# A change to a kernel

A Trainium2 kernel in raw Bass. Each change is traced through the code before it is run; then its result is given, and at the end why.

## The inputs

From the reference program:

~~~python
kernel_name = 'mk_macaron_d1_jaxref_r8_69a1c3'
~~~

The reference program's inputs, by name, type and shape:

~~~text
L0_attn_x: float32 [4, 1024, 128]
L0_attn_Wq: float32 [128, 128]
L0_attn_bq: float32 [128]
L0_attn_Wk: float32 [128, 128]
L0_attn_bk: float32 [128]
L0_attn_Wv: float32 [128, 128]
L0_attn_bv: float32 [128]
L0_attn_Wq2: float32 [128, 128]
L0_attn_bq2: float32 [128]
L0_attn_Wk2: float32 [128, 128]
L0_attn_bk2: float32 [128]
L0_attn_Wv2: float32 [128, 128]
L0_attn_bv2: float32 [128]
L0_attn_Wo: float32 [128, 128]
L0_attn_bo: float32 [128]
L0_attn_gamma: float32 [128]
L0_attn_beta: float32 [128]
L0_ffn_gate_w: float32 [8, 128]
L0_ffn_w1: float32 [8, 128, 512]
L0_ffn_b1: float32 [8, 512]
L0_ffn_w2: float32 [8, 512, 128]
L0_ffn_b2: float32 [8, 128]
~~~

## The kernel

This version passes the check below.

~~~python
from contextlib import ExitStack
import concourse.bass as bass
from concourse import mybir
P = 128
B, L, D = 4, 1024, 128
E, F, TOPK = 8, 512, 2
H, DH = 16, 8
J = L // P
NC = TOPK * J
FC = F // P
NT = (L * TOPK - E) // P + E
SLOTS = NT * P
NTP = NT + 2
XS = 16.0
EPS_FFN, EPS_ATTN_OUT, EPS_QK = 1e-5, 1e-3, 1e-6
ALU = mybir.AluOpType
ACT = mybir.ActivationFunctionType
AX = mybir.AxisListType.X
F32, F16, I32 = mybir.dt.float32, mybir.dt.float16, mybir.dt.int32
U32, U8 = mybir.dt.uint32, mybir.dt.uint8
HALF = 2
RMAX = bass.bass_isa.ReduceOp.max
def macaron(nc, A_x, Wq, bq, Wk, bk, Wv, bv, Wq2, bq2, Wk2, bk2, Wv2, bv2, Wo, bo, gamma, beta,
            gate_w, w1, b1, w2, b2, out):
    with ExitStack() as ctx:
        def sb(name, shape, dt=F32):
            return ctx.enter_context(nc.sbuf_tensor(name, shape, dt))
        def ps(name, shape, dt=F32):
            return ctx.enter_context(nc.psum_tensor(name, shape, dt))
        def sem(name):
            return ctx.enter_context(nc.semaphore(name))
        s_x_in = sem("x_in")
        s_w1_in = sem("w1_in")
        s_w2_in = sem("w2_in")
        s_b1_in = sem("b1_in")
        s_b2_in = sem("b2_in")
        s_gate_in = sem("gate_in")
        s_wqkv_in = sem("wqkv_in")
        s_wqkv2_in = sem("wqkv2_in")
        s_wo_in = sem("wo_in")
        s_bcol_in = sem("bcol_in")
        s_brow_in = sem("brow_in")
        s_zero_set = sem("zero_set")
        s_xs_zeroed = sem("xs_zeroed")
        s_consts = sem("consts")
        s_dve_order = sem("dve_order")
        s_absmax = sem("absmax")
        s_absmax_all = sem("absmax_all")
        s_scales = sem("scales")
        s_w1_hi = sem("w1_hi")
        s_w2_hi = sem("w2_hi")
        s_w1_lo = sem("w1_lo")
        s_w2_lo = sem("w2_lo")
        s_b1_hi = sem("b1_hi")
        s_b1_lo = sem("b1_lo")
        s_sel16 = sem("sel16")
        s_b2_zero = sem("b2_zero")
        s_gate_ps = sem("gate_ps")
        s_gate_sb = sem("gate_sb")
        s_wT_ps = sem("wT_ps")
        s_wT_sb = sem("wT_sb")
        s_wf_ps = sem("wf_ps")
        s_wf_sb = sem("wf_sb")
        s_bf_ps = sem("bf_ps")
        s_bf_sb = sem("bf_sb")
        s_ln_stats = sem("ln_stats")
        s_xn = sem("xn")
        s_xhi = sem("xhi")
        s_xs_rows = sem("xs_rows")
        s_xnT_ps = sem("xnT_ps")
        s_xnT_sb = sem("xnT_sb")
        s_logits = sem("logits")
        s_zs = sem("zs")
        s_ez = sem("ez")
        s_e2 = sem("e2")
        s_z2 = sem("z2")
        s_tile_counts = sem("tile_counts")
        s_prefix = sem("prefix")
        s_eids = sem("eids")
        s_gates = sem("gates")
        s_gT_ps = sem("gT_ps")
        s_gT_sb = sem("gT_sb")
        s_b2_ps = sem("b2_ps")
        s_b2_added = sem("b2_added")
        s_pos = sem("pos")
        s_xT_ps = sem("xT_ps")
        s_xT_sb = sem("xT_sb")
        s_h_ps = sem("h_ps")
        s_h_hi = sem("h_hi")
        s_h_lo = sem("h_lo")
        s_y_ps = sem("y_ps")
        s_y_sb = sem("y_sb")
        s_y_stored = sem("y_stored")
        s_gathered = sem("gathered")
        s_comb = sem("comb")
        s_xa = sem("xa")
        s_xaT_ps = sem("xaT_ps")
        s_xaT_sb = sem("xaT_sb")
        s_v_ps = sem("v_ps")
        s_v_sb = sem("v_sb")
        s_q_ps = sem("q_ps")
        s_k_ps = sem("k_ps")
        s_zq = sem("zq")
        s_zk = sem("zk")
        s_eq = sem("eq")
        s_ek = sem("ek")
        s_fq = sem("fq")
        s_fk = sem("fk")
        s_s_ps = sem("s_ps")
        s_s_sb = sem("s_sb")
        s_o_ps = sem("o_ps")
        s_o_sb = sem("o_sb")
        s_oT_ps = sem("oT_ps")
        s_oT_sb = sem("oT_sb")
        s_wo_ps = sem("wo_ps")
        s_yn = sem("yn")
        s_x2 = sem("x2")
        s_out_stored = sem("out_stored")
        scattered = [sem(f"scattered{b}") for b in range(B)]
        slots_in = [[sem(f"slots_in{i}{k}") for k in "abc"] for i in range(2)]
        xs_dram = [nc.dram_tensor(f"xs_dram{b}", [SLOTS, 2 * D], F16).ap() for b in range(B)]
        y_dram = [nc.dram_tensor(f"y_dram{b}", [SLOTS, D], F32).ap() for b in range(B)]
        x = sb("x", [P, B * J, D])
        w1_bytes = sb("w1_bytes", [P, E * 2 * F * HALF], U8)
        w2_bytes = sb("w2_bytes", [P, E * 2 * F * HALF], U8)
        w1s, w2s = w1_bytes[:].bitcast(F16), w2_bytes[:].bitcast(F16)
        wraw = sb("wraw", [P, E * F])
        wraw2 = sb("wraw2", [P, E * F])
        b1raw = sb("b1raw", [40, F])
        b1s = sb("b1s", [P, F], F16)
        b1h = sb("b1h", [40, F], F16)
        sel_bytes = sb("sel_bytes", [P, E * P * HALF], U8)
        sel = sel_bytes[:].bitcast(F16)
        b2bd = sb("b2bd", [P, J * D])
        gate_sb = sb("gate_sb", [E, D])
        gateT = sb("gateT", [P, E])
        wq_sb = sb("wq_sb", [P, 3, D])
        wqT = sb("wqT", [P, 3, D])
        wq2_sb = sb("wq2_sb", [P, 3, D])
        wf = sb("wf", [P, 3, D])
        wo_sb = sb("wo_sb", [P, D])
        bcol = sb("bcol", [P, 4])
        brow = sb("brow", [P, 5, D])
        bfold = sb("bfold", [P, 2, D])
        bvcol = sb("bvcol", [P, 1])
        amax = sb("amax", [P, 4])
        amax_all = sb("amax_all", [P, 4])
        scl = sb("scl", [P, 8])
        ident = sb("ident", [P, P])
        ident16 = sb("ident16", [P, P], F16)
        tri = sb("tri", [P, P])
        ones = sb("ones", [P, P])
        headmask = sb("headmask", [P, P])
        rev = sb("rev", [P, E])
        thr = sb("thr", [P, J])
        tnum = sb("tnum", [P, NTP])
        keep = sb("keep", [P, B * E * NC])
        z0 = sb("z0", [P, 64])
        st = sb("st", [P, B * J, 6])
        lnw = sb("lnw", [P, 8, B * J])
        lni = sb("lni", [P, B * J], I32)
        xn = sb("xn", [P, 2, J, D])
        xnT = sb("xnT", [P, L])
        xs = sb("xs", [P, B * J, 2 * D], F16)
        zl = sb("zl", [P, 4, B * J, E])
        small = sb("small", [P, 8, B * J])
        masks = sb("masks", [P, B, E, NC])
        incl = sb("incl", [P, B, E, NC])
        mpos = sb("mpos", [P, B, E, NC])
        cnt = sb("cnt", [P, 6, B, E])
        cmp = sb("cmp", [P, B, E, J])
        cmpt = sb("cmpt", [1, B, NTP, E])
        eidf = sb("eidf", [1, B, NTP])
        eidw = sb("eidw", [1, B, NT])
        eids = sb("eids", [1, 2 * B * NT], I32)
        posf = sb("posf", [P, 3, B, NC], I32)
        posr = sb("posr", [P, B, NC])
        rows = sb("rows", [P, 2 * B, NC], I32)
        g12 = sb("g12", [P, 2 * B, NC])
        gT = sb("gT", [P, 2, P])
        xsort = [sb(f"xsort{i}", [P, NT, 2 * D], F16) for i in range(2)]
        xT = sb("xT", [P, 2, 2 * P], F16)
        hh = sb("hh", [P, 2, F], F16)
        hl = sb("hl", [P, 2, F], F16)
        yall = sb("yall", [P, NT, D])
        yg = wraw2[:, 0:NC * D].rearrange("p (c d) -> p c d", c=NC)
        qk = wraw2[:, NC * D:].rearrange("p (i j d) -> p i j d", i=2, j=J)
        xaT, vT = wraw[:, 0:L], wraw[:, L:2 * L]
        tmp = wraw[:, 2 * L:].rearrange("p (i j d) -> p i j d", i=2, j=J)
        sbd = sb("sbd", [P, P])
        qks = sb("qks", [P, J, H])
        rq = sb("rq", [P, J, H])
        LB = [ps(f"LB{i}", [P, 512]) for i in range(4)]
        xTp = ps("xTp", [P, 1024], F16)
        hp = [ps(f"hp{i}", [P, 512]) for i in range(2)]
        yp = ps("yp", [P, 512])
        def xb(b):
            return x[:, b * J:(b + 1) * J, :]
        def lb3(i):
            return LB[i][:, :].rearrange("p (j d) -> p j d", j=4)
        PLAN = [("R", 0, [0, 1, 2, 3]), ("C", 0), ("C", 1), ("C", 2), ("M", 0), ("M", 1), ("R", 1, [0, 1]),
                ("C", 3), ("C", 4), ("M", 2), ("M", 3), ("R", 1, [2, 3]), ("C", 5), ("F", 0), ("C", 6),
                ("F", 1), ("C", 7), ("F", 2), ("F", 3)]
        SPLIT = [(0, 5), (5, 13), (13, NT)]
        def r_index(f, bs):
            return 0 if f == 0 else 1 + bs[0] // 2
        def stats_count(kind, f, bs):
            n = 0
            for job in PLAN:
                if job[0] == "R":
                    n += 1
                    if kind == "R" and (f, bs) == job[1:]:
                        return n
                if job[0] == "M":
                    if kind == "M" and f == job[1]:
                        return n + 1 + bs
                    n += 2
        def steps(engine, first, two_steps, step):
            first()
            step(0, 0)
            with engine.Fori(1, NT - 3, 2) as t:
                two_steps(t)
            two_steps(NT - 2)
        def beyond(t):
            return isinstance(t, int) and t >= NT
        block = ctx.enter_context(nc.Block())
        @block.sync
        def _(sp):
            for b in range(B):
                sp.dma_start(xb(b), A_x[b].rearrange("(p j) h -> p j h", j=J)).then_inc(s_x_in, 16)
            sp.dma_start(gate_sb[:], gate_w).then_inc(s_gate_in, 16)
            sp.dma_start(wraw[:].rearrange("p (e f) -> p e f", e=E), w1.rearrange("e p f -> p e f")).then_inc(s_w1_in, 16)
            for r in (0, 32):
                sp.dma_start(b1raw[r:r + E, :], b1).then_inc(s_b1_in, 16)
            sp.dma_start(wraw2[:].rearrange("p (e c d) -> p e c d", e=E, c=FC),
                         w2.rearrange("e (c p) d -> p e c d", p=P)).then_inc(s_w2_in, 16)
            def load_slots(i):
                sp.wait_ge(scattered[i % B], 16 * NC * (i // B + 1))
                if i >= 2:
                    sp.wait_ge(s_xT_ps, NT * (i - 1))
                else:
                    sp.wait_ge(s_xs_zeroed, 16 * B)
                src = xs_dram[i % B].rearrange("(p t) c -> p t c", t=NT)
                for (lo, hi), landed in zip(SPLIT, slots_in[i % 2]):
                    sp.dma_start(xsort[i % 2][:, lo:hi, :], src[:, lo:hi, :]).then_inc(landed, 16)
            def store_slots(i):
                dst = y_dram[i % B].rearrange("(p t) c -> p t c", t=NT)
                for lo, hi in SPLIT:
                    sp.wait_ge(s_y_sb, NT * i + hi)
                    sp.dma_start(dst[:, lo:hi, :], yall[:, lo:hi, :]).then_inc(s_y_stored, 16)
            load_slots(0)
            load_slots(1)
            for i in range(2 * B):
                store_slots(i)
                if i + 2 < 2 * B:
                    load_slots(i + 2)
            for b in range(B):
                sp.wait_ge(s_comb, B + b + 1)
                sp.dma_start(out[b].rearrange("(p j) h -> p j h", j=J), xb(b)).then_inc(s_out_stored, 16)
            sp.wait_ge(s_out_stored, 16 * B)
        @block.gpsimd
        def _(pool):
            g = nc.gpsimd
            n = 0
            def order(ins):
                nonlocal n
                n += 1
                ins.then_inc(s_consts, 1)
                pool.wait_ge(s_consts, n)
            order(g.memset(ones[:], 1.0))
            order(g.affine_select(ident[:], ones[:], [[-1, P]], ALU.is_equal, 0.0, base=0, channel_multiplier=1))
            order(g.affine_select(tri[:], ones[:], [[1, P]], ALU.is_gt, 0.0, base=0, channel_multiplier=-1))
            hm = headmask[:].rearrange("p (h e) -> p h e", e=DH)
            order(g.affine_select(hm, ones[:].rearrange("p (h e) -> p h e", e=DH), [[-DH, H], [0, DH]], ALU.is_ge, 0.0,
                                  base=0, channel_multiplier=1))
            order(g.affine_select(hm, hm, [[DH, H], [0, DH]], ALU.is_ge, 0.0, base=DH - 1, channel_multiplier=-1))
            order(g.iota(rev[:], [[-1, E]], base=E, channel_multiplier=0, allow_small_or_imprecise_dtypes=True))
            order(g.iota(thr[:], [[P, J]], base=0, channel_multiplier=0, allow_small_or_imprecise_dtypes=True))
            order(g.iota(tnum[:], [[1, NTP]], base=0, channel_multiplier=0, allow_small_or_imprecise_dtypes=True))
            order(g.memset(keep[:], 1.0))
            order(g.memset(keep[:].rearrange("p (g c) -> p g c", c=NC)[:, :, 0:1], 0.0))
            pool.wait_ge(s_zero_set, 1)
            for b in range(B):
                pool.dma_start(xs_dram[b].rearrange("(p t) c -> p t c", t=NT), xsort[0][:]).then_inc(s_xs_zeroed, 16)
            pool.wait_ge(s_b2_zero, 1)
            for r in range(2):
                for j in range(J):
                    k = r * 64 + j * E
                    pool.dma_start(b2bd[k:k + E, j * D:(j + 1) * D], b2).then_inc(s_b2_in, 16)
            pool.wait_ge(s_absmax, 1)
            g.partition_all_reduce(amax_all[:, 0:2], amax[:, 0:2], P, RMAX).then_inc(s_absmax_all, 1)
            pool.wait_ge(s_absmax, 2)
            g.partition_all_reduce(amax_all[:, 2:3], amax[:, 2:3], P, RMAX).then_inc(s_absmax_all, 1)
            def scatter(i):
                b = i % B
                pool.wait_ge(s_pos, i + 1)
                pool.wait_ge(s_xs_rows, i + 1)
                if i == 0:
                    pool.wait_ge(s_xs_zeroed, 16 * B)
                for c in range(NC):
                    g.indirect_dma_start(
                        out=xs_dram[b], out_offset=bass.IndirectOffsetOnAxis(ap=rows[:, i, c:c + 1], axis=0),
                        in_=xs[:, b * J + c % J, :], in_offset=None).then_inc(scattered[b], 16)
            def gather(i):
                b = i % B
                pool.wait_ge(s_y_stored, 16 * len(SPLIT) * (i + 1))
                if i:
                    pool.wait_ge(s_comb, i)
                for c in range(NC):
                    g.indirect_dma_start(
                        out=yg[:, c, :], out_offset=None, in_=y_dram[b],
                        in_offset=bass.IndirectOffsetOnAxis(ap=rows[:, i, c:c + 1], axis=0)).then_inc(s_gathered, 16)
            for i in range(B):
                scatter(i)
            gather(0)
            gather(1)
            scatter(4)
            scatter(5)
            gather(2)
            gather(3)
            scatter(6)
            scatter(7)
            for i in range(B, 2 * B):
                gather(i)
        @block.tensor
        def _(pe):
            mm, tr = nc.tensor.matmul, nc.tensor.transpose
            def setup():
                pe.wait_ge(s_consts, 10)
                pe.wait_ge(s_gate_in, 16)
                tr(LB[0][:, 0:E], gate_sb[:], ident[0:E, 0:E]).then_inc(s_gate_ps, 1)
            def fold():
                pe.wait_ge(s_wqkv_in, 16 * 3)
                for i in range(3):
                    last = tr(LB[1][:, i * D:(i + 1) * D], wq_sb[:, i, :], ident[:])
                last.then_inc(s_wT_ps, 1)
                pe.wait_ge(s_wT_sb, 1)
                pe.wait_ge(s_wqkv2_in, 16 * 3)
                for i in range(3):
                    last = mm(LB[1][:, i * D:(i + 1) * D], wqT[:, i, :], wq2_sb[:, i, :], start=True, stop=True)
                last.then_inc(s_wf_ps, 1)
            def fold_biases():
                pe.wait_ge(s_bcol_in, 16 * 4)
                for i in range(2):
                    mm(LB[3][:, i * D:(i + 1) * D], bcol[:, i:i + 1].broadcast_to([P, P]), wq2_sb[:, i, :], start=True, stop=True)
                mm(LB[3][:, 2 * D:2 * D + 1], wq2_sb[:, 2, :], bcol[:, 2:3], start=True, stop=True).then_inc(s_bf_ps, 1)
            def route(f, bs):
                for b in bs:
                    i = f * B + b
                    pe.wait_ge(s_xn, i + 1)
                    if i:
                        pe.wait_ge(s_xnT_sb, i)
                    if i == 0:
                        pe.wait_ge(s_gate_sb, 1)
                    if i == 1:
                        pe.wait_ge(s_wf_sb, 1)
                    if b == bs[0] and f:
                        pe.wait_ge(s_x2, bs[-1] + 1)
                    for j in range(J):
                        last = tr(LB[j // 4][:, (j % 4) * P:(j % 4 + 1) * P], xn[:, b % 2, j, :], ident[:])
                    last.then_inc(s_xnT_ps, 1)
                    pe.wait_ge(s_xnT_sb, i + 1)
                    for j in range(J):
                        last = mm(LB[2][:, (b * J + j) * E:(b * J + j + 1) * E], xnT[:, j * P:(j + 1) * P], gateT[:],
                                  start=True, stop=True)
                    last.then_inc(s_logits, 1)
                    if i == 0:
                        fold()
                q = r_index(f, bs)
                pe.wait_ge(s_tile_counts, q + 1)
                for k, lhs in enumerate((tri, ones)):
                    for b in bs:
                        last = mm(LB[3][:, (k * B + b) * E:(k * B + b + 1) * E], lhs[:], incl[:, b, :, NC - 1],
                                  start=True, stop=True)
                last.then_inc(s_prefix, 1)
                pe.wait_ge(s_gates, q + 1)
                pe.wait_ge(s_eids, q + 1)
                for h in range(len(bs) // 2):
                    b = bs[2 * h]
                    last = tr(LB[3][:, h * P:(h + 1) * P], zl[:, 3, b * J:(b + 2) * J, :].rearrange("p j e -> p (j e)"), ident[:])
                last.then_inc(s_gT_ps, 1)
                pe.wait_ge(s_gT_sb, q + 1)
                if f == 0:
                    pe.wait_ge(s_b2_in, 16 * 2 * J)
                for b in bs:
                    h, r = (b - bs[0]) // 2, 64 * (b % 2)
                    if b != bs[0]:
                        pe.wait_ge(s_b2_added, f * B + b)
                    for k in range(2):
                        last = mm(LB[k][:], gT[r:r + 64, h, :], b2bd[r:r + 64, k * 512:(k + 1) * 512], start=True, stop=True)
                    last.then_inc(s_b2_ps, 1)
                if f == 0:
                    fold_biases()
            def ffn(i):
                g0 = i * NT
                slots = xsort[i % 2][:].rearrange("p t c -> p (t c)")
                def experts(t):
                    word = pe.value_load(eids[0:1, bass.ds(t + g0, 1)])
                    return [pe.snap(w % E) for w in (word, word // E, word // (E * E))]
                def slot_rows(t):
                    return [slots[:, bass.ds(t * (2 * D) + k * D, D)] for k in range(2)]
                def weights(table, e):
                    pick = sel_bytes[:, bass.ds(e * (P * HALF), P * HALF)].bitcast(F16)
                    return pick, [[table[:, bass.ds(e * (2 * F * HALF) + (part * F + c * P) * HALF, P * HALF)].bitcast(F16)
                                   for part in range(2)] for c in range(FC)]
                def address(aps, stationary):
                    for ap in aps:
                        pe.lower_ap(ap, for_matmul_weights=stationary)
                def turn(t, src):
                    for k in range(2):
                        last = tr(xTp[:, k * P:(k + 1) * P], src[k], ident16[:])
                    last.then_inc(s_xT_ps, 1)
                def up(t, p, pick, w, src):
                    pe.wait_ge(s_xT_sb, t + (g0 + 1))
                    hi, lo = xT[:, p, 0:P], xT[:, p, P:2 * P]
                    for c, (wh, wl) in enumerate(w):
                        o = hp[p][:, c * P:(c + 1) * P]
                        mm(o, b1s[:, c * P:(c + 1) * P], pick, start=True, stop=False)
                        mm(o, wh, hi, start=False, stop=False)
                        mm(o, wh, lo, start=False, stop=False)
                        last = mm(o, wl, hi, start=False, stop=True)
                        if c == 0 and not beyond(t + 1):
                            turn(t + 1, src)
                    last.then_inc(s_h_ps, 1)
                def down(t, p, w):
                    pe.wait_ge(s_h_lo, t + (g0 + 1))
                    if not (isinstance(t, int) and t + g0 == 0):
                        pe.wait_ge(s_y_sb, t + g0)
                    for c, (wh, wl) in enumerate(w):
                        h1, h2 = hh[:, p, c * P:(c + 1) * P], hl[:, p, c * P:(c + 1) * P]
                        mm(yp[:, 0:D], h1, wh, start=(c == 0), stop=False)
                        mm(yp[:, 0:D], h1, wl, start=False, stop=False)
                        last = mm(yp[:, 0:D], h2, wh, start=False, stop=(c == FC - 1))
                    last.then_inc(s_y_ps, 1)
                def one_step(t, p, e_now, e_next):
                    if not beyond(t + 1):
                        pick, w1e = weights(w1_bytes, e_next)
                        address([part for chunk in w1e for part in chunk], True)
                        address([pick], False)
                    src = slot_rows(t + 2) if not beyond(t + 2) else []
                    address(src, True)
                    if not beyond(t + 1):
                        up(t + 1, 1 - p, pick, w1e, src)
                    _, w2e = weights(w2_bytes, e_now)
                    address([part for chunk in w2e for part in chunk], False)
                    down(t, p, w2e)
                def step(t, p):
                    e = experts(t)
                    one_step(t, p, e[0], e[1])
                def two_steps(t):
                    e = experts(t)
                    one_step(t, 1, e[0], e[1])
                    one_step(t + 1, 0, e[1], e[2])
                def first():
                    pe.wait_ge(s_eids, 1 if i < B else (2 if i < 6 else 3))
                    if i == 0:
                        pe.wait_ge(s_w1_hi, 1)
                        pe.wait_ge(s_w1_lo, 1)
                        pe.wait_ge(s_b1_lo, 1)
                        pe.wait_ge(s_sel16, 1)
                    for landed in slots_in[i % 2]:
                        pe.wait_ge(landed, 16 * (i // 2 + 1))
                    turn(0, slot_rows(0))
                    up(0, 0, *weights(w1_bytes, experts(0)[0]), slot_rows(1))
                    if i == 0:
                        pe.wait_ge(s_w2_hi, 1)
                        pe.wait_ge(s_w2_lo, 1)
                steps(pe, first, two_steps, step)
            def attend(b):
                pe.wait_ge(s_xa, b + 1)
                for j in range(J):
                    last = tr(LB[j // 4][:, (j % 4) * P:(j % 4 + 1) * P], tmp[:, 0, j, :], ident[:])
                last.then_inc(s_xaT_ps, 1)
                pe.wait_ge(s_xaT_sb, b + 1)
                for k in range(2):
                    last = mm(LB[k][:], wf[:, 2, :], xaT[:, k * 512:(k + 1) * 512], start=True, stop=True)
                last.then_inc(s_v_ps, 1)
                for j in range(J):
                    last = mm(LB[2 + j // 4][:, (j % 4) * D:(j % 4 + 1) * D], xaT[:, j * P:(j + 1) * P], wf[:, 1, :],
                              start=True, stop=True)
                last.then_inc(s_k_ps, 1)
                pe.wait_ge(s_v_sb, b + 1)
                for j in range(J):
                    last = mm(LB[j // 4][:, (j % 4) * D:(j % 4 + 1) * D], xaT[:, j * P:(j + 1) * P], wf[:, 0, :],
                              start=True, stop=True)
                last.then_inc(s_q_ps, 1)
                pe.wait_ge(s_zk, b + 1)
                pe.wait_ge(s_fq, b + 1)
                pe.wait_ge(s_fk, b + 1)
                for j in range(J):
                    last = mm(LB[2][:, 0:P], qk[:, 1, j, :], qk[:, 0, j, :], start=(j == 0), stop=(j == J - 1))
                last.then_inc(s_s_ps, 1)
                pe.wait_ge(s_s_sb, b + 1)
                for j in range(J):
                    last = mm(LB[j // 4][:, (j % 4) * D:(j % 4 + 1) * D], vT[:, j * P:(j + 1) * P], sbd[:], start=True, stop=True)
                last.then_inc(s_o_ps, 1)
                pe.wait_ge(s_o_sb, b + 1)
                for j in range(J):
                    last = tr(LB[j // 4][:, (j % 4) * P:(j % 4 + 1) * P], tmp[:, 1, j, :], ident[:])
                last.then_inc(s_oT_ps, 1)
                pe.wait_ge(s_oT_sb, b + 1)
                for j in range(J):
                    last = mm(LB[2 + j // 4][:, (j % 4) * D:(j % 4 + 1) * D], xaT[:, j * P:(j + 1) * P], wo_sb[:], start=True, stop=True)
                last.then_inc(s_wo_ps, 1)
            setup()
            for job in PLAN:
                if job[0] == "R":
                    route(job[1], job[2])
                elif job[0] == "C":
                    ffn(job[1])
                elif job[0] == "M":
                    if job[1] == 0:
                        pe.wait_ge(s_wf_sb, 1)
                        pe.wait_ge(s_bf_sb, 1)
                        pe.wait_ge(s_wo_in, 16)
                        pe.wait_ge(s_b2_added, B)
                    attend(job[1])
        @block.scalar
        def _(act):
            a = nc.scalar.activation
            def setup():
                for i, w in enumerate((Wq, Wk, Wv)):
                    act.dma_start(wq_sb[:, i, :], w).then_inc(s_wqkv_in, 16)
                for i, w in enumerate((Wq2, Wk2, Wv2)):
                    act.dma_start(wq2_sb[:, i, :], w).then_inc(s_wqkv2_in, 16)
                act.dma_start(wo_sb[:], Wo).then_inc(s_wo_in, 16)
                for i, v in enumerate((bq, bk, bv, bv2)):
                    act.dma_start(bcol[:, i:i + 1], v.rearrange("(p a) -> p a", a=1)).then_inc(s_bcol_in, 16)
                for i, v in enumerate((bq2, bk2, bo, gamma, beta)):
                    act.dma_start(brow[:, i, :], v.rearrange("(a d) -> a d", a=1).broadcast_to([P, D])).then_inc(s_brow_in, 16)
                act.wait_ge(s_gate_ps, 1)
                a(gateT[:], LB[0][:, 0:E], ACT.Copy).then_inc(s_gate_sb, 1)
            def fold():
                act.wait_ge(s_wT_ps, 1)
                a(wqT[:].rearrange("p i d -> p (i d)"), LB[1][:, 0:3 * D], ACT.Copy).then_inc(s_wT_sb, 1)
                act.wait_ge(s_wf_ps, 1)
                a(wf[:].rearrange("p i d -> p (i d)"), LB[1][:, 0:3 * D], ACT.Copy).then_inc(s_wf_sb, 1)
            def split_weights():
                act.wait_ge(s_scales, 1)
                act.wait_ge(s_w1_in, 16)
                a(w1s.rearrange("p (e k f) -> p e k f", e=E, k=2)[:, :, 0, :], wraw[:].rearrange("p (e f) -> p e f", e=E),
                  ACT.Copy, scale=scl[:, 0:1]).then_inc(s_w1_hi, 1)
                act.wait_ge(s_b1_in, 32)
                a(b1s[0:E, :], b1raw[0:E, :], ACT.Copy, scale=scl[0:E, 2:3])
                a(b1h[32:40, :], b1raw[32:40, :], ACT.Copy, scale=scl[32:40, 2:3]).then_inc(s_b1_hi, 1)
                act.wait_ge(s_scales, 2)
                act.wait_ge(s_w2_in, 16)
                a(w2s.rearrange("p (e k f) -> p e k f", e=E, k=2)[:, :, 0, :], wraw2[:].rearrange("p (e f) -> p e f", e=E),
                  ACT.Copy, scale=scl[:, 1:2]).then_inc(s_w2_hi, 1)
            def normalise(dst, src, lo, last_sem):
                for j in range(J):
                    last = a(dst[:, j, :], src[:, j, :], ACT.Identity, scale=lnw[:, 5, lo + j:lo + j + 1],
                             bias=lnw[:, 6, lo + j:lo + j + 1])
                last.then_inc(last_sem, 1)
            def evacuate(dst, banks, sem):
                for k in range(2):
                    last = a(dst[:, k * 512:(k + 1) * 512], LB[banks + k][:], ACT.Copy)
                last.then_inc(sem, 1)
            def route(f, bs):
                q = r_index(f, bs)
                act.wait_ge(s_ln_stats, stats_count("R", f, bs))
                for b in bs:
                    i = f * B + b
                    if i >= 2:
                        act.wait_ge(s_xnT_ps, i - 1)
                        act.wait_ge(s_xs_rows, i - 1)
                    normalise(xn[:, b % 2], xb(b), b * J, s_xn)
                    act.wait_ge(s_xn, i + 1)
                    if f:
                        act.wait_ge(scattered[b], 16 * NC)
                    a(xs[:, b * J:(b + 1) * J, 0:D], xn[:, b % 2], ACT.Copy, scale=XS).then_inc(s_xhi, 1)
                    act.wait_ge(s_xnT_ps, i + 1)
                    if i:
                        act.wait_ge(s_logits, i)
                    evacuate(xnT, 0, s_xnT_sb)
                    if i == 0:
                        fold()
                if f == 0:
                    split_weights()
                act.wait_ge(s_zs, q + 1)
                lo, hi = bs[0] * J, (bs[-1] + 1) * J
                a(zl[:, 1, lo:hi, :], zl[:, 0, lo:hi, :], ACT.Exp).then_inc(s_ez, 1)
                act.wait_ge(s_z2, q + 1)
                a(small[:, 3, lo:hi], small[:, 2, lo:hi], ACT.Exp).then_inc(s_e2, 1)
                act.wait_ge(s_gT_ps, q + 1)
                n = len(bs) // 2 * P
                a(gT[:].rearrange("p h t -> p (h t)")[:, 0:n], LB[3][:, 0:n], ACT.Copy).then_inc(s_gT_sb, 1)
            def ffn(i):
                g0 = i * NT
                results = yall[:].rearrange("p t c -> p (t c)")
                def high(t, p):
                    act.wait_ge(s_h_ps, t + (g0 + 1))
                    a(hh[:, p, :], hp[p][:], ACT.Relu).then_inc(s_h_hi, 1)
                def result(t):
                    act.wait_ge(s_y_ps, t + (g0 + 1))
                    if isinstance(t, int) and t == 0 and i:
                        act.wait_ge(s_y_stored, 16 * len(SPLIT) * i)
                    a(results[:, bass.ds(t * D, D)], yp[:, 0:D], ACT.Copy).then_inc(s_y_sb, 1)
                def step(t, p):
                    if not beyond(t + 1):
                        high(t + 1, 1 - p)
                    result(t)
                def two_steps(t):
                    step(t, 1)
                    step(t + 1, 0)
                steps(act, lambda: high(0, 0), two_steps, step)
            def attend(b):
                act.wait_ge(s_ln_stats, stats_count("M", b, 0))
                normalise(tmp[:, 0], xb(b), b * J, s_xa)
                act.wait_ge(s_xaT_ps, b + 1)
                evacuate(xaT, 0, s_xaT_sb)
                act.wait_ge(s_v_ps, b + 1)
                if b == 0:
                    act.wait_ge(s_bf_sb, 1)
                for k in range(2):
                    last = a(vT[:, k * 512:(k + 1) * 512], LB[k][:], ACT.Identity, bias=bvcol[:])
                last.then_inc(s_v_sb, 1)
                act.wait_ge(s_zk, b + 1)
                a(xn[:, 1], xn[:, 1], ACT.Exp).then_inc(s_ek, 1)
                act.wait_ge(s_zq, b + 1)
                a(xn[:, 0], xn[:, 0], ACT.Exp).then_inc(s_eq, 1)
                act.wait_ge(s_oT_ps, b + 1)
                evacuate(xaT, 0, s_oT_sb)
                act.wait_ge(s_ln_stats, stats_count("M", b, 1))
                normalise(tmp[:, 1], qk[:, 0], b * J, s_yn)
            setup()
            for job in PLAN:
                if job[0] == "R":
                    route(job[1], job[2])
                elif job[0] == "C":
                    ffn(job[1])
                elif job[0] == "M":
                    attend(job[1])
        @block.vector
        def _(dve):
            v = nc.vector
            n = 0
            def link(ins):
                nonlocal n
                n += 1
                ins.then_inc(s_dve_order, 1)
                dve.wait_ge(s_dve_order, n)
            def setup():
                v.memset(xsort[0][:].rearrange("p t c -> p (t c)").bitcast(U32), 0).then_inc(s_zero_set, 1)
                v.memset(b2bd[:], 0.0).then_inc(s_b2_zero, 1)
                link(v.memset(b1s[:].bitcast(U32), 0))
                v.memset(amax[:], 0.0)
                dve.wait_ge(s_consts, 10)
                link(v.tensor_copy(ident16[:], ident[:]))
                v.tensor_tensor(sel.rearrange("p (e t) -> p e t", e=E), ident16[:, 0:E].unsqueeze(2).broadcast_to([P, E, P]),
                                ident16[:, 32:32 + E].unsqueeze(2).broadcast_to([P, E, P]), ALU.add).then_inc(s_sel16, 1)
            def weight_scales():
                dve.wait_ge(s_w1_in, 16)
                v.tensor_reduce(amax[:, 0:1], wraw[:], AX, ALU.max, apply_absolute_value=True)
                dve.wait_ge(s_b1_in, 32)
                v.tensor_reduce(amax[0:E, 1:2], b1raw[0:E, :], AX, ALU.max, apply_absolute_value=True).then_inc(s_absmax, 1)
                dve.wait_ge(s_absmax_all, 1)
                link(v.scalar_tensor_tensor(scl[:, 4:5], amax_all[:, 0:1], float(D), amax_all[:, 1:2], ALU.mult, ALU.max))
                power(4, 0, 2.0 ** 8)
                v.tensor_scalar(scl[:, 2:3], scl[:, 0:1], XS, None, ALU.mult).then_inc(s_scales, 1)
            def power(src, dst, by):
                link(v.tensor_scalar(scl[:, src:src + 1], scl[:, src:src + 1], 1e-30, 1e30, ALU.max, ALU.min))
                bits = scl[:].bitcast(U32)
                link(v.tensor_scalar(bits[:, src:src + 1], bits[:, src:src + 1], 0x7F800000, 0x7F800000,
                                     ALU.bitwise_and, ALU.bitwise_xor))
                link(v.tensor_scalar(scl[:, dst:dst + 1], scl[:, src:src + 1], by, None, ALU.mult))
            def weight_lows():
                dve.wait_ge(s_w1_hi, 1)
                w = w1s.rearrange("p (e k f) -> p e k f", e=E, k=2)
                raw = wraw[:].rearrange("p (e f) -> p e f", e=E)
                v.scalar_tensor_tensor(w[:, :, 1, :], raw, scl[:, 0:1], w[:, :, 0, :], ALU.mult, ALU.subtract).then_inc(s_w1_lo, 1)
                dve.wait_ge(s_b1_hi, 1)
                v.scalar_tensor_tensor(b1s[32:40, :], b1raw[32:40, :], scl[32:40, 2:3], b1h[32:40, :], ALU.mult,
                                       ALU.subtract).then_inc(s_b1_lo, 1)
                dve.wait_ge(s_w2_in, 16)
                v.tensor_reduce(amax[:, 2:3], wraw2[:], AX, ALU.max, apply_absolute_value=True).then_inc(s_absmax, 1)
                dve.wait_ge(s_absmax_all, 2)
                link(v.tensor_copy(scl[:, 5:6], amax_all[:, 2:3]))
                power(5, 1, 2.0 ** 12)
                link(v.tensor_tensor(scl[:, 6:7], scl[:, 1:2], scl[:, 2:3], ALU.mult))
                link(v.reciprocal(scl[:, 3:4], scl[:, 6:7]))
                v.tensor_scalar(scl[:, 3:4], scl[:, 3:4], 0.5, None, ALU.mult).then_inc(s_scales, 1)
                dve.wait_ge(s_w2_hi, 1)
                w = w2s.rearrange("p (e k f) -> p e k f", e=E, k=2)
                raw = wraw2[:].rearrange("p (e f) -> p e f", e=E)
                v.scalar_tensor_tensor(w[:, :, 1, :], raw, scl[:, 1:2], w[:, :, 0, :], ALU.mult, ALU.subtract).then_inc(s_w2_lo, 1)
            def statistics(src, lo, m, eps):
                for j in range(m):
                    last = v.bn_stats(st[:, lo + j, :], src[:, j, :])
                link(last)
                W = [lnw[:, k, lo:lo + m] for k in range(8)]
                me, qe, mo, qo = (st[:, lo:lo + m, k] for k in (1, 2, 4, 5))
                v.tensor_tensor(W[1], qe, qo, ALU.add)
                v.tensor_tensor(W[2], me, mo, ALU.add)
                link(v.tensor_tensor(W[0], me, mo, ALU.subtract))
                link(v.scalar_tensor_tensor(W[0], W[0], float(D // 4), W[0], ALU.mult, ALU.mult))
                link(v.tensor_tensor(W[0], W[0], W[1], ALU.add))
                link(v.tensor_scalar(W[0], W[0], 1.0 / D, eps, ALU.mult, ALU.add))
                ib = lni[:, lo:lo + m]
                link(v.tensor_scalar(ib, W[0].bitcast(I32), 1, None, ALU.logical_shift_right))
                link(v.tensor_scalar(W[5].bitcast(I32), ib, -1.0, float(0x5F3759DF), ALU.mult, ALU.add))
                for _ in range(3):
                    link(v.scalar_tensor_tensor(W[3], W[5], -0.5, W[5], ALU.mult, ALU.mult))
                    link(v.tensor_tensor(W[3], W[3], W[0], ALU.mult))
                    link(v.scalar_tensor_tensor(W[5], W[3], 1.5, W[5], ALU.add, ALU.mult))
                v.scalar_tensor_tensor(W[6], W[2], -0.5, W[5], ALU.mult, ALU.mult).then_inc(s_ln_stats, 1)
            def rowsplit(f, b):
                i = f * B + b
                dve.wait_ge(s_xhi, i + 1)
                dst = xs[:, b * J:(b + 1) * J, :]
                v.scalar_tensor_tensor(dst[:, :, D:2 * D], xn[:, b % 2], XS, dst[:, :, 0:D], ALU.mult,
                                       ALU.subtract).then_inc(s_xs_rows, 1)
            def route(f, bs):
                q, nb = r_index(f, bs), len(bs)
                lo, hi, m = bs[0] * J, (bs[-1] + 1) * J, nb * J
                b0, b1_ = bs[0], bs[-1] + 1
                if f == 0:
                    dve.wait_ge(s_x_in, 16 * B)
                statistics(x[:, lo:hi, :], lo, m, EPS_FFN)
                if f == 0:
                    weight_scales()
                for b in bs:
                    rowsplit(f, b)
                if f == 0:
                    weight_lows()
                Z, EZ, T, G = (zl[:, k, lo:hi, :] for k in range(4))
                m1, s1, m2, e2, c1, rs, g1, c2 = (small[:, k, lo:hi] for k in range(8))
                def each(a):
                    return a.unsqueeze(2).broadcast_to([P, m, E])
                revb = rev[:].unsqueeze(1).broadcast_to([P, m, E])
                dve.wait_ge(s_logits, f * B + bs[-1] + 1)
                lg = LB[2][:, lo * E:hi * E].rearrange("p (j e) -> p j e", e=E)
                link(v.tensor_reduce(m1, lg, AX, ALU.max))
                v.tensor_tensor(Z, lg, each(m1), ALU.subtract).then_inc(s_zs, 1)
                dve.wait_ge(s_zs, q + 1)
                def first_of(eqm, k):
                    link(v.tensor_tensor(eqm, eqm, revb, ALU.mult))
                    link(v.tensor_reduce(c1, eqm, AX, ALU.max))
                    for b in bs:
                        r = slice((b - b0) * J, (b - b0 + 1) * J)
                        mk = masks[:, b, :, k * J:(k + 1) * J].rearrange("p e j -> p j e")
                        last = v.tensor_tensor(mk, eqm[:, r, :], each(c1)[:, r, :], ALU.is_equal)
                    link(last)
                def mask(b, k):
                    return masks[:, b, :, k * J:(k + 1) * J].rearrange("p e j -> p j e")
                link(v.tensor_scalar(T, Z, 0.0, None, ALU.is_ge))
                first_of(T, 0)
                for b in bs:
                    r = slice((b - b0) * J, (b - b0 + 1) * J)
                    last = v.scalar_tensor_tensor(T[:, r, :], mask(b, 0), -3.0e38, Z[:, r, :], ALU.mult, ALU.add)
                link(last)
                v.tensor_reduce(m2, T, AX, ALU.max).then_inc(s_z2, 1)
                dve.wait_ge(s_z2, q + 1)
                link(v.tensor_tensor(T, T, each(m2), ALU.is_equal))
                first_of(T, 1)
                mf, inf, kf = (t[:].rearrange("p b e c -> p (b e c)") for t in (masks, incl, masks))
                w0, w1_ = b0 * E * NC, b1_ * E * NC
                v.tensor_tensor_scan(inf[:, w0:w1_], keep[:, 0:w1_ - w0], mf[:, w0:w1_], 0.0, ALU.mult, ALU.add)\
                    .then_inc(s_tile_counts, 1)
                dve.wait_ge(s_ez, q + 1)
                link(v.tensor_reduce(s1, EZ, AX, ALU.add))
                link(v.reciprocal(rs, s1))
                link(v.tensor_scalar(s1, rs, 0.5, None, ALU.mult))
                dve.wait_ge(s_e2, q + 1)
                link(v.tensor_tensor(e2, e2, s1, ALU.mult))
                for b in bs:
                    r = slice((b - b0) * J, (b - b0 + 1) * J)
                    i = f * B + b
                    v.tensor_tensor(G[:, r, :], mask(b, 0), each(s1)[:, r, :], ALU.mult)
                    v.tensor_tensor(T[:, r, :], mask(b, 1), each(e2)[:, r, :], ALU.mult)
                    v.tensor_scalar(g12[:, i, 0:J], s1[:, r], scl[:, 3:4], 2.0, ALU.mult, ALU.mult)
                    last = v.tensor_scalar(g12[:, i, J:NC], e2[:, r], scl[:, 3:4], 2.0, ALU.mult, ALU.mult)
                link(last)
                v.tensor_tensor(G, G, T, ALU.add).then_inc(s_gates, 1)
                dve.wait_ge(s_prefix, q + 1)
                C = [cnt[:, k, b0:b1_, :] for k in range(6)]
                base = LB[3][:, b0 * E:b1_ * E].rearrange("p (b e) -> p b e", e=E)
                total = LB[3][:, (B + b0) * E:(B + b1_) * E].rearrange("p (b e) -> p b e", e=E)
                v.tensor_copy(C[4], base)
                cm = cmp[:, b0:b1_, :, :]
                for b in bs:
                    last = v.tensor_tensor(cmp[:, b], total[:, b - b0, :].unsqueeze(2).broadcast_to([P, E, J]),
                                           thr[:].unsqueeze(1).broadcast_to([P, E, J]), ALU.is_gt)
                link(last)
                link(v.tensor_reduce(C[0].rearrange("p b e -> p (b e)"), cm.rearrange("p b e k -> p (b e) k"), AX, ALU.add))
                for b in bs:
                    last = v.tensor_tensor_scan(cnt[:, 1, b, :], ones[:, 0:E], cnt[:, 0, b, :], 0.0, ALU.mult, ALU.add)
                link(last)
                link(v.scalar_tensor_tensor(C[2], C[0], -float(P), C[4], ALU.mult, ALU.add))
                link(v.scalar_tensor_tensor(C[3], C[1], float(P), C[2], ALU.mult, ALU.add))
                for b in bs:
                    last = v.tensor_tensor(cmpt[:, b], cnt[0:1, 1, b, :].unsqueeze(1).broadcast_to([1, NTP, E]),
                                           tnum[0:1, :].unsqueeze(2).broadcast_to([1, NTP, E]), ALU.is_le)
                link(last)
                link(v.tensor_reduce(eidf[:, b0:b1_, :].rearrange("p b t -> p (b t)"),
                                     cmpt[:, b0:b1_].rearrange("p b t e -> p (b t) e"), AX, ALU.add))
                ef, ew = eidf[:, b0:b1_, :], eidw[:, b0:b1_, :]
                link(v.tensor_scalar(ef, ef, float(E - 1), None, ALU.min))
                link(v.scalar_tensor_tensor(ew, ef[:, :, 2:NT + 2], float(E), ef[:, :, 1:NT + 1], ALU.mult, ALU.add))
                e0 = (f * B + b0) * NT
                v.scalar_tensor_tensor(eids[:, e0:e0 + nb * NT].rearrange("p (b t) -> p b t", b=nb), ew, float(E),
                                       ef[:, :, 0:NT], ALU.mult, ALU.add).then_inc(s_eids, 1)
                for b in bs:
                    i = f * B + b
                    link(v.tensor_tensor(mpos[:, b], incl[:, b], cnt[:, 3, b, :].unsqueeze(2).broadcast_to([P, E, NC]), ALU.add))
                    link(v.tensor_tensor(mpos[:, b], mpos[:, b], masks[:, b], ALU.mult))
                    link(v.tensor_reduce(posr[:, b, :], mpos[:, b].rearrange("p e c -> p c e"), AX, ALU.add))
                    link(v.tensor_scalar(posf[:, 0, b, :], posr[:, b, :], -1.0, float(SLOTS - 1), ALU.add, ALU.min))
                    v.tensor_scalar(posf[:, 1, b, :], posf[:, 0, b, :], 7, None, ALU.logical_shift_right)
                    link(v.tensor_scalar(posf[:, 2, b, :], posf[:, 0, b, :], P - 1, None, ALU.bitwise_and))
                    v.scalar_tensor_tensor(rows[:, i, :], posf[:, 2, b, :], float(NT), posf[:, 1, b, :], ALU.mult,
                                           ALU.add).then_inc(s_pos, 1)
                for b in bs:
                    i = f * B + b
                    dve.wait_ge(s_b2_ps, i + 1)
                    for k in range(2):
                        last = v.tensor_tensor(xb(b)[:, 4 * k:4 * k + 4, :], xb(b)[:, 4 * k:4 * k + 4, :], lb3(k), ALU.add)
                    last.then_inc(s_b2_added, 1)
            def ffn(i):
                g0 = i * NT
                def columns(t, p):
                    dve.wait_ge(s_xT_ps, t + (g0 + 1))
                    v.tensor_copy(xT[:, p, :], xTp[:, 0:2 * P]).then_inc(s_xT_sb, 1)
                def low(t, p):
                    dve.wait_ge(s_h_hi, t + (g0 + 1))
                    v.scalar_tensor_tensor(hl[:, p, :], hp[p][:], 0.0, hh[:, p, :], ALU.max, ALU.subtract).then_inc(s_h_lo, 1)
                def first():
                    columns(0, 0)
                    columns(1, 1)
                    low(0, 0)
                def step(t, p):
                    if not beyond(t + 2):
                        columns(t + 2, p)
                    if not beyond(t + 1):
                        low(t + 1, 1 - p)
                def two_steps(t):
                    step(t, 1)
                    step(t + 1, 0)
                steps(dve, first, two_steps, step)
            def combine(i, done=None):
                b = i % B
                dve.wait_ge(s_gathered, 16 * NC * (i + 1))
                for k in range(TOPK):
                    for j in range(J):
                        c = k * J + j
                        last = v.scalar_tensor_tensor(xb(b)[:, j, :], yg[:, c, :], g12[:, i, c:c + 1], xb(b)[:, j, :],
                                                      ALU.mult, ALU.add)
                    if k == 0:
                        link(last)
                last.then_inc(s_comb, 1)
                dve.wait_ge(s_comb, i + 1)
            def attend(b):
                combine(b)
                statistics(xb(b), b * J, J, EPS_FFN)
                for i, ready, bank, zsem in ((1, s_k_ps, 2, s_zk), (0, s_q_ps, 0, s_zq)):
                    dve.wait_ge(ready, b + 1)
                    for k in range(2):
                        last = v.tensor_tensor(qk[:, i, 4 * k:4 * k + 4, :], lb3(bank + k),
                                               bfold[:, i, :].unsqueeze(1).broadcast_to([P, 4, D]), ALU.add)
                    link(last)
                    v.tensor_scalar(xn[:, i], qk[:, i], 0.0, None, ALU.min).then_inc(zsem, 1)
                for i, ready, fsem in ((1, s_ek, s_fk), (0, s_eq, s_fq)):
                    dve.wait_ge(ready, b + 1)
                    v.scalar_tensor_tensor(qk[:, i], qk[:, i], 0.0, xn[:, i], ALU.max, ALU.add).then_inc(fsem, 1)
                dve.wait_ge(s_fq, b + 1)
                dve.wait_ge(s_fk, b + 1)
                link(v.tensor_tensor(tmp[:, 1], qk[:, 0], qk[:, 1], ALU.mult))
                link(v.tensor_reduce(qks[:], tmp[:, 1].rearrange("p j (h e) -> p j h e", e=DH), AX, ALU.add))
                link(v.tensor_scalar(qks[:], qks[:], EPS_QK, None, ALU.add))
                link(v.reciprocal(rq[:], qks[:]))
                dve.wait_ge(s_s_ps, b + 1)
                v.tensor_tensor(sbd[:], LB[2][:, 0:P], headmask[:], ALU.mult).then_inc(s_s_sb, 1)
                bob, betab, gammab = (brow[:, k, :].unsqueeze(1).broadcast_to([P, J, D]) for k in (2, 4, 3))
                v.tensor_tensor(tmp[:, 0], tmp[:, 0], bob, ALU.add)
                link(v.tensor_tensor(xb(b), xb(b), betab, ALU.add))
                dve.wait_ge(s_o_ps, b + 1)
                for k in range(2):
                    last = v.tensor_tensor(tmp[:, 1, 4 * k:4 * k + 4, :].rearrange("p j (h e) -> p (j h) e", e=DH),
                                           LB[k][:].rearrange("p (g e) -> p g e", e=DH),
                                           rq[:, 4 * k:4 * k + 4, :].rearrange("p j h -> p (j h)").unsqueeze(2)
                                           .broadcast_to([P, 4 * H, DH]), ALU.mult)
                last.then_inc(s_o_sb, 1)
                dve.wait_ge(s_wo_ps, b + 1)
                for k in range(2):
                    last = v.tensor_tensor(qk[:, 0, 4 * k:4 * k + 4, :], lb3(2 + k), tmp[:, 0, 4 * k:4 * k + 4, :], ALU.add)
                link(last)
                statistics(qk[:, 0], b * J, J, EPS_ATTN_OUT)
                dve.wait_ge(s_yn, b + 1)
                link(v.tensor_tensor(tmp[:, 1], tmp[:, 1], gammab, ALU.mult))
                v.tensor_tensor(xb(b), xb(b), tmp[:, 1], ALU.add).then_inc(s_x2, 1)
                dve.wait_ge(s_x2, b + 1)
            def finish(b):
                combine(B + b)
            def fold_biases():
                dve.wait_ge(s_brow_in, 16 * 5)
                dve.wait_ge(s_bf_ps, 1)
                v.tensor_tensor(bvcol[:], LB[3][:, 2 * D:2 * D + 1], bcol[:, 3:4], ALU.add)
                v.tensor_tensor(bfold[:], LB[3][:, 0:2 * D].rearrange("p (i d) -> p i d", i=2), brow[:, 0:2, :], ALU.add)\
                    .then_inc(s_bf_sb, 1)
            setup()
            for job in PLAN:
                if job[0] == "R":
                    route(job[1], job[2])
                    if job[1] == 0:
                        fold_biases()
                elif job[0] == "C":
                    ffn(job[1])
                elif job[0] == "M":
                    attend(job[1])
                else:
                    finish(job[1])
def kernel(**inputs):
    import numpy as _np
    import concourse.bacc as _bacc
    from concourse import mybir as _mybir
    from concourse.bass_utils import run_bass_kernel_spmd as _run
    names = ["L0_attn_" + n for n in ("x", "Wq", "bq", "Wk", "bk", "Wv", "bv", "Wq2", "bq2", "Wk2", "bk2", "Wv2", "bv2",
                                      "Wo", "bo", "gamma", "beta")]
    names += ["L0_ffn_" + n for n in ("gate_w", "w1", "b1", "w2", "b2")]
    nc = _bacc.Bacc("TRN2", target_bir_lowering=False, num_devices=1)
    arrays, args = {}, []
    for name in names:
        a = _np.ascontiguousarray(inputs[name])
        arrays[f"in_{name}_dram"] = a
        args.append(nc.dram_tensor(f"in_{name}_dram", a.shape, _mybir.dt.from_np(a.dtype), kind="ExternalInput").ap())
    args.append(nc.dram_tensor("out_dram", (B, L, D), _mybir.dt.float32, kind="ExternalOutput").ap())
    macaron(nc, *args)
    r = _run(nc, [arrays], core_ids=[0])
    return r.results[0]["out_dram"]
~~~

## The check

Each version is built for the chip and then run in the instruction-level simulator with its race detector on. The run must end, and the outputs must be finite and agree with the reference within bounds. A version can fail by a data race, a semaphore race, a deadlock, NaN or inf, wrong values, a read of memory that it has not written, or a refusal by the build. The simulator fills memory that was never written with NaN and refuses most reads of bytes that still belong to an earlier tile. The race detector takes semaphore waits and drains, with what follows from them, as order. Queue order serves between TensorE's matmuls and transposes, except in the row-tile case below; on another engine it does not order a compute instruction's write after an earlier compute instruction's read, whatever the distance. It also counts as data races, when nothing orders them, two engines on one PSUM bank and 32-partition quadrant, reads included; two matmuls from different row tiles of one tiling mode into one bank and quadrant; and two Pool instructions in which different Q7 cores both read or both write the same 16 partitions, the cores being counted from each operand's start partition. A wait on an engine's compute instruction covers its earlier compute instructions. Most reads of SBUF or PSUM bytes last written under another tensor's name are refused, padding included.

## Change 1, to the kernel above

~~~diff
--- before.py
+++ after.py
@@ -325,6 +325,7 @@
         @block.tensor
         def _(pe):
             mm, tr = nc.tensor.matmul, nc.tensor.transpose
+            word = pe.alloc_register("experts_of_tiles")
             def setup():
                 pe.wait_ge(s_consts, 10)
                 pe.wait_ge(s_gate_in, 16)
@@ -394,9 +395,11 @@
             def ffn(i):
                 g0 = i * NT
                 slots = xsort[i % 2][:].rearrange("p t c -> p (t c)")
-                def experts(t):
-                    word = pe.value_load(eids[0:1, bass.ds(t + g0, 1)])
-                    return [pe.snap(w % E) for w in (word, word // E, word // (E * E))]
+                def fetch(t):
+                    pe.reg_load(word, eids[0:1, bass.ds(t + g0, 1)])
+                def experts():
+                    w = pe.snap(word)
+                    return [pe.snap(q % E) for q in (w, w // E, w // (E * E))]
                 def slot_rows(t):
                     return [slots[:, bass.ds(t * (2 * D) + k * D, D)] for k in range(2)]
                 def weights(table, e):
@@ -423,14 +426,16 @@
                             turn(t + 1, src)
                     last.then_inc(s_h_ps, 1)
                 def down(t, p, w):
-                    pe.wait_ge(s_h_lo, t + (g0 + 1))
-                    if not (isinstance(t, int) and t + g0 == 0):
+                    if isinstance(t, int) and t == 0:
+                        pe.wait_ge(s_h_hi, g0 + 1)
+                    else:
                         pe.wait_ge(s_y_sb, t + g0)
                     for c, (wh, wl) in enumerate(w):
-                        h1, h2 = hh[:, p, c * P:(c + 1) * P], hl[:, p, c * P:(c + 1) * P]
-                        mm(yp[:, 0:D], h1, wh, start=(c == 0), stop=False)
-                        mm(yp[:, 0:D], h1, wl, start=False, stop=False)
-                        last = mm(yp[:, 0:D], h2, wh, start=False, stop=(c == FC - 1))
+                        for part in (wh, wl):
+                            mm(yp[:, 0:D], hh[:, p, c * P:(c + 1) * P], part, start=(c == 0 and part is wh), stop=False)
+                    pe.wait_ge(s_h_lo, t + (g0 + 1))
+                    for c, (wh, wl) in enumerate(w):
+                        last = mm(yp[:, 0:D], hl[:, p, c * P:(c + 1) * P], wh, start=False, stop=(c == FC - 1))
                     last.then_inc(s_y_ps, 1)
                 def one_step(t, p, e_now, e_next):
                     if not beyond(t + 1):
@@ -445,11 +450,14 @@
                     address([part for chunk in w2e for part in chunk], False)
                     down(t, p, w2e)
                 def step(t, p):
-                    e = experts(t)
+                    e = experts()
+                    fetch(t + 1)
                     one_step(t, p, e[0], e[1])
                 def two_steps(t):
-                    e = experts(t)
+                    e = experts()
                     one_step(t, 1, e[0], e[1])
+                    if not beyond(t + 2):
+                        fetch(t + 2)
                     one_step(t + 1, 0, e[1], e[2])
                 def first():
                     pe.wait_ge(s_eids, 1 if i < B else (2 if i < 6 else 3))
@@ -461,7 +469,8 @@
                     for landed in slots_in[i % 2]:
                         pe.wait_ge(landed, 16 * (i // 2 + 1))
                     turn(0, slot_rows(0))
-                    up(0, 0, *weights(w1_bytes, experts(0)[0]), slot_rows(1))
+                    fetch(0)
+                    up(0, 0, *weights(w1_bytes, experts()[0]), slot_rows(1))
                     if i == 0:
                         pe.wait_ge(s_w2_hi, 1)
                         pe.wait_ge(s_w2_lo, 1)
~~~

### Trace

1. Hunks in order.
 - Block head: one PE register `word`, allocated once.
 - `experts`: `value_load` becomes `fetch(t)` (`reg_load` of `eids[t+g0]`) plus `experts()`, which snaps `word` and three digits.
 - `down`: the opening waits change (`s_h_lo`, `s_y_sb`, now `s_h_hi`), and the twelve matmuls into `yp` are reordered, with the `s_h_lo` wait in the middle. It touches `hh`, `hl`, `yp`.
 - `step`/`two_steps`: `fetch(t + 1)` and a guarded `fetch(t + 2)` are placed ahead of need.
 - `first`: `fetch(0)` before `up(0, 0, ...)`.

2. Constants. NT = (2048 - 8)//128 + 8 = 15 + 8 = 23, so `Fori(1, 20, 2)` runs t = 1, 3, ..., 19, then `two_steps(21)`. The `eids` tensor holds 2·4·23 = 184 words, and g0 for i = 7 is 161.

3. Does each `experts()` see the word of its own tile? `first` loads word 0 and uses digit 0 for `up(0)`. `step(0,0)` snaps the same word 0, then `fetch(1)`. Loop trip t = 1 snaps word 1, runs tile 1, fetches word 3, runs tile 2. Trip t = 11 snaps word 11, which trip 9 fetched. Trip 19 fetches word 21. `two_steps(21)` snaps word 21; `beyond(23)` is true, so nothing more is fetched. The next `ffn` begins with `fetch(0)`. Every word matches.

4. Does the rewrite of `word` spoil digits still in use? In `two_steps`, `e[1]` and `e[2]` are used after `fetch(t + 2)`. They came from `pe.snap(q % E)`, taken before the fetch, over `w = pe.snap(word)`. A snap is the form that turns a register into a value; only a value built straight from the register goes stale. The snap is traced again at the head of the loop body, so each trip reads the carried register. The digits survive the fetch.

5. Bounds and ordering of the early read. The largest index in the loop is 19 + 2 + 161 = 182; `two_steps(21)` adds no fetch, so 183 is never exceeded. The lookahead never leaves the current 23 words of pass i. `first` waits for `s_eids` at 1, 2 or 3 before `fetch(0)`: passes 0-3 need route 0, passes 4-5 the second route, passes 6-7 the third. Later routes write other 23-word ranges (`e0 = (f * B + b0) * NT`), so no write overlaps a read.

6. Operand legality: `reg_load` takes one int32 SBUF word of partition 0, the same slice `value_load` read. The digits are still bounded by `% E`, so the weight slices keep their 0..7 range. One extra live register is carried; the printed lines give no limit to test it against.

7. `down` at t = 0: it waits for `s_h_hi >= g0 + 1` only. Who wrote `hh[:, 0]`? ACT's `high(0, 0)`, whose increment is the (g0+1)th: 23 per pass gives 23i + 1. For i = 3 that is 70. The read of `hh` is ordered.

8. The same line drops the `s_y_sb >= g0` wait for i > 0. Could PE overwrite `yp` while ACT still reads tile 22 of the previous pass? On ACT the previous pass ends with `result(22)`, and `high(0, 0)` of pass i comes later in the same queue. The Trainium skill states ScalarE's queue is strict FIFO, and under the check a wait on a compute instruction covers its engine's earlier compute instructions. With i = 1, `s_h_hi >= 24` therefore covers `result(22)`, whose increment made `s_y_sb` 23. The dropped wait is implied, for data and for bank alike.

9. `down` at t > 0: the first eight matmuls read `hh[:, p]` behind `s_y_sb >= t + g0` only. Is `high(t)` done? ACT's `step(t-1)` issues `high(t, ...)`, then `result(t-1)`, whose increment brings `s_y_sb` to g0 + t. At t = 1: `high(1, 1)`, then `result(0)` giving g0 + 1. At t = 12: `high(12, 0)` precedes `result(11)`, g0 + 12. At t = 22: `step(21, 1)` issues `high(22, 0)`, as `beyond(22)` is false, then `result(21)`, g0 + 22. Hence the wait covers both the `yp` reader and the `hh` writer.

10. `hl` is read only after `pe.wait_ge(s_h_lo, t + (g0 + 1))`, the count left by `low(t)`. That closes the write-read pair.

11. Does the later `s_h_lo` wait expose buffer reuse? `up(t+2)` rewrites `hp[p]`, which DVE's `low(t)` read; PE runs `up(t+1)`, `down(t)`, `up(t+2)`, and `down(t)` still contains the wait. For the next pass, `down(22)` waits for its `low` before `up(0)` touches `hp[0]`. On the other side, `high(t+2)` rewriting `hh[p]` waits for `s_h_ps` from `up(t+2)`, after all twelve matmuls of `down(t)`. `low(t+2)` follows `s_h_hi` of that same tile, so `hl[p]` is protected too.

12. PSUM banks while the first eight matmuls overlap `low(t)`: PE writes `yp`, DVE reads `hp[p]`. The eight tensors are LB0-3, `xTp`, two `hp` and `yp`, each 2 KiB, so each is its own bank. ACT cannot read `yp` until `s_y_ps`, incremented by the twelfth matmul. No shared bank arises.

13. Accumulation: `start` is true for c = 0 with `part is wh` alone, the first of twelve into `yp[:, 0:D]`. The Trainium skill's PSUM page says such a matmul clears the bank's bits and later ones add. No other group uses that bank between the halves. Terms are h1·wh, h1·wl, h2·wh for each of four chunks, the same twelve products; only summation order differs. `stop` falls on c = 3.

14. Cycle of waits? `up(t+1)` is issued before `down(t)`, so ACT's `high(t+1)` can pass and reach `result(t)`. `low(t)` needs only `s_h_hi` and, ahead in DVE's queue, `columns(t+1)`, whose transposes were issued inside `up(t)`. At t = 0, `high(0)` needs only `up(0)`. No loop closes, and increments on every semaphore are unchanged in number and owner.

15. Weighing: the riskiest new access is the `hh` read at t > 0 without its own count, closed by `high(t + 1, 1 - p)` standing before `result(t)` in ACT's `step`. The remaining uncertainty is register handling in the builder. The forecast is a clean run.

Verdict before the run: it passes the check (chance of passing: 91 in 100).

### Result

The version passed the check.

## Why change 1 passed

A near version failed with a data race:

~~~text
RaceCondition: Single-core race (core 0)
READ(hh) without proper synchronization with prior op WRITE(hh) which is Activation instruction #117, but this READ is only synchronized with Activation instructions through #116.
Prior Instruction I-5226 : ACT Activation wait:S[h_ps]>=24 out=[dt.float16@hh_set:[[1024, 128], [1, 512]]] in=[dt.float32@hp0_set:[[512, 128], [1, 512]], 0, 1, 0] func=ActivationFunctionType.Relu  update:S[h_hi]++1
[cut]
~~~

From that version to this one:

~~~diff
--- before.py
+++ after.py
@@ -427,6 +427,6 @@
                     last.then_inc(s_h_ps, 1)
                 def down(t, p, w):
-                    if isinstance(t, int) and t + g0 == 0:
-                        pe.wait_ge(s_h_hi, 1)
+                    if isinstance(t, int) and t == 0:
+                        pe.wait_ge(s_h_hi, g0 + 1)
                     else:
                         pe.wait_ge(s_y_sb, t + g0)
~~~

The easiest place to break was the first `down` of a later pass. At t > 0 the wait `pe.wait_ge(s_y_sb, t + g0)` also covers the `hh` writer, because ACT's `step` issues `high(t + 1, 1 - p)` before `result(t)`. At t = 0 that order fails: the last increment counted in `s_y_sb >= g0` is `result(22)` of the previous pass, and `high(0, 0)` of the new pass comes after it on ACT.

The line that keeps it right is `pe.wait_ge(s_h_hi, g0 + 1)`, taken under `if isinstance(t, int) and t == 0:`. It counts `high(0, 0)` itself. By the stated rule of the check that a wait on an engine's compute instruction covers its earlier compute instructions, it also covers `result(22)`, the last reader of `yp`.

The near version used that wait only where `t + g0 == 0`, so pass 1 fell to `s_y_sb >= 23`. Its message fits: the unprotected write to `hh` is the Relu with `wait:S[h_ps]>=24`, which is tile 0 of pass 1 (23 + 1). It is Activation instruction #117, while the read is synchronized only through #116, which is likely that pass-0 `result(22)`. The reading matmul is not printed; likely it is the first of that `down`.

On a chip. No chip run of this version is shown, and a pass in the simulator leaves that open.

The trace in hindsight. Steps 7 to 9 decided it: step 7 tied the t = 0 read to count 23i + 1, step 8 showed the dropped `s_y_sb` wait is implied, and step 9 showed why t > 0 needs no count of its own. The near run confirms that t = 0 is the exception. Recounted: 23 tiles per pass, 184 words, top fetched index 182, twelve matmuls. The pass settles, in the simulator, the doubt that steps 6 and 15 left over the carried register. Step 6 rested on an unprinted register limit; the build accepted it.

To carry over. When a wait is replaced by one on a later result of the same engine, check at the first trip of each pass that the needed write precedes the counted instruction; here it holds inside a pass but not across the pass boundary.
